# A change to a kernel

A Trainium2 kernel in Tile. Each change is traced through the code before it is run; then its result is given, and at the end why.

## The inputs

From the reference program:

~~~python
kernel_name = 'mk_xattn_ffn_d2_seqx_r4_1d689b'
~~~

The reference program's inputs, by name, type and shape:

~~~text
x: float32 [4, 1024, 256]
ctx_1024: float32 [4, 77, 256]
mask_BxSxS2_ff0: float32 [4, 1024, 77]
L0_xattn_Wq: float32 [256, 256]
L0_xattn_bq: float32 [256]
L0_xattn_Wk: float32 [256, 256]
L0_xattn_bk: float32 [256]
L0_xattn_Wv: float32 [256, 256]
L0_xattn_bv: float32 [256]
L0_xattn_Wo: float32 [256, 256]
L0_xattn_bo: float32 [256]
L0_ffn_proj_w: float32 [6, 256]
L0_ffn_anchors: float32 [6, 6]
L0_ffn_routing_temp: float32 []
L0_ffn_w1: float32 [6, 256, 128]
L0_ffn_w2: float32 [6, 128, 256]
L1_xattn_w_q: float32 [256, 256]
L1_xattn_w_kv: float32 [256, 32]
L1_xattn_w_concat: float32 [256, 256]
L1_ffn_w1: float32 [256, 1024]
L1_ffn_b1: float32 [1024]
L1_ffn_w2: float32 [1024, 256]
L1_ffn_b2: float32 [256]
~~~

## The kernel

This version passes the check below. Parts that the changes do not touch are left out, as marked.

~~~python
from contextlib import ExitStack
import concourse.bass as bass
import concourse.tile as tile
from concourse import mybir
from concourse.masks import make_identity
from concourse._compat import with_exitstack
F32 = mybir.dt.float32
F32R = mybir.dt.float32r
F16 = mybir.dt.float16
I32 = mybir.dt.int32
I16 = mybir.dt.int16
AF = mybir.ActivationFunctionType
ALU = mybir.AluOpType
AX = mybir.AxisListType
PSUM = bass.MemoryType.PSUM
DRAM = bass.MemoryType.DRAM
NB = 8
TB = 512
T = 77
MAGIC = 1.5 * 2.0 ** 15
PSB, EB, STB, QB, NUM, HL, XN = 3, 4, 4, 1, 2, 3, 1
KK, GB, HB, HLB, WB, LAG = 3, 3, 4, 4, 2, 2
def general(tc, x, ctxt, mask, Wq, bq, Wk, bk, Wv, bv, Wo, bo,
            proj_w, anchors, temp, f0w1, f0w2, w_q, w_kv, w_cat, f1w1, f1b1, f1w2, f1b2, out):
    nc = tc.nc
    V, S, G, PE, SP = nc.vector, nc.scalar, nc.gpsimd, nc.tensor, nc.sync
    es = ExitStack()
    wp = es.enter_context(tc.tile_pool(name="gen_w", bufs=1))
    p = es.enter_context(tc.tile_pool(name="gen", bufs=1))
    ps = es.enter_context(tc.tile_pool(name="gen_ps", bufs=1, space=PSUM))
# ... lines 31 to 33 left out
    id_ = wp.tile([128, 128], F32, name="g_id")
    make_identity(nc, id_)
    def bank(name, bufs=2):
        return ps.tile([128, 512], F32, name=name, tag="b", bufs=4)
    def rows(src, n, name):
        t = wp.tile([128, n], F32, name=name)
        SP.dma_start(out=t, in_=bass.AP(src.tensor, src.offset, [[0, 128], [1, n]]))
        return t
    def chunks(W, cols, name):
        t = wp.tile([128, W.shape[0] // 128, cols], F32, name=name)
        SP.dma_start(out=t, in_=W.rearrange("(c p) f -> p c f", p=128))
        return t
    def transposed(W, name):
        raw = p.tile([128, 2, 256], F32, name=name + "_r", tag="raw")
        SP.dma_start(out=raw, in_=W.rearrange("(c p) i -> p c i", p=128))
        t = wp.tile([128, 2, 256], F32, name=name)
        for i in range(2):
            pt = bank("g_wT")
            for o in range(2):
                PE.transpose(pt[:, o * 128:o * 128 + 128], raw[:, o, i * 128:i * 128 + 128], id_)
            V.tensor_copy(t[:, i, :], pt[:, 0:256])
        return t
# ... lines 56 to 59 left out
    for i in range(2):
        t = wp.tile([128, 2, 256], F32, name=f"g_kv{i}")
        for c in range(2):
            V.tensor_copy(t[:, c, :].rearrange("p (h d) -> p h d", d=16),
                          kvr[:, c, 16 * i:16 * i + 16][:, None, :].to_broadcast([128, 16, 16]))
        kv1.append(t)
    e1 = wp.tile([128, 2, 6, 128], F32, name="g_e1")
    for e in range(6):
# ... lines 68 to 72 left out
    an, tp = rows(anchors.rearrange("e d -> (e d)"), 36, "g_an"), rows(temp, 1, "g_tp")
    V.tensor_scalar(tp, tp, 0.1, None, ALU.max)
    V.reciprocal(tp, tp)
    V.tensor_scalar(tp, tp, 0.5, None, ALU.mult)
    pw = wp.tile([6, 256], F32, name="g_pw")
    SP.dma_start(out=pw, in_=proj_w)
    pj = wp.tile([128, 2, 6], F32, name="g_pj")
# ... lines 80 to 83 left out
    mlt = wp.tile([128, 6, 6], F32, name="g_mlt")
    G.memset(mlt, 1.0)
    G.affine_select(out=mlt, in_=mlt, compare_op=ALU.is_gt, fill=0.0, base=0, pattern=[[1, 6], [-1, 6]], channel_multiplier=0)
    thr = wp.tile([128, 6], F32, name="g_thr")
    for e in range(6):
        G.memset(thr[:, e:e + 1], float(e - 3))
    hm8 = wp.tile([128, 8], F32, name="g_hm8")
# ... lines 91 to 93 left out
    qtr = wp.tile([128, 1], F32, name="g_qtr")
    V.memset(qtr, 0.25)
    def norm(src):
        st = p.tile([128, 6], F32, name="g_st", tag="st")
        mv = p.tile([128, 2], F32, name="g_mv", tag="mv")
        V.bn_stats(st, src)
        V.bn_aggr(mv, st)
        v = p.tile([128, 1], F32, name="g_v", tag="v")
        y = p.tile([128, 1], F32, name="g_y", tag="y")
        t = p.tile([128, 1], F32, name="g_t", tag="t")
# ... lines 104 to 110 left out
        xn = p.tile([128, 256], F32, name="g_xn", tag="xn")
        V.tensor_scalar(xn, src, mv[:, 0:1], y[:, 0:1], ALU.subtract, ALU.mult)
        return turn(xn, 2)
    def turn(src, n, rows_=128):
        t = p.tile([128, n, 128], F32, name="g_T", tag=f"T{n}", bufs=2)
        for lo in range(0, n, 4):
            m = min(4, n - lo)
            pt = bank("g_Tp")
            for c in range(m):
                PE.transpose(pt[:, c * 128:c * 128 + rows_], src[:, (lo + c) * 128:(lo + c) * 128 + 128], id_[:rows_, :rows_])
            V.tensor_copy(t[:, lo:lo + m, 0:rows_], pt.rearrange("p (c r) -> p c r", r=128)[:, 0:m, 0:rows_])
        return t
    def product(o, xT, n, W):
        for c in range(n):
            PE.matmul(o, xT(c), W(c), start=(c == 0), stop=(c == n - 1))
    def attention(X, cT, it, wq, wk_, wv_, wo, bias, masked):
        xT = norm(X)
        q = p.tile([128, 256], F32, name="g_q", tag="q")
        pq = bank("g_pq")
        product(pq[:, 0:256], lambda c: xT[:, c, :], 2, lambda c: wq[:, c, :])
        k = p.tile([T, 256], F32, name="g_k", tag="k")
        pk = bank("g_pk")
        product(pk[0:T, 0:256], lambda c: cT[:, c, 0:T], 2, lambda c: wk_[:, c, :])
        v = p.tile([T, 256], F32, name="g_v2", tag="v2")
        pv = bank("g_pv")
        product(pv[0:T, 0:256], lambda c: cT[:, c, 0:T], 2, lambda c: wv_[:, c, :])
        if bias:
            V.tensor_tensor(q, pq[:, 0:256], bq_b, ALU.add)
            V.tensor_tensor(k, pk[0:T, 0:256], bk_b[0:T], ALU.add)
            V.tensor_tensor(v, pv[0:T, 0:256], bv_b[0:T], ALU.add)
        else:
            V.tensor_copy(q, pq[:, 0:256])
            V.tensor_copy(k, pk[0:T, 0:256])
# ... lines 144 to 146 left out
        s = p.tile([128, 16, T], F32, name="g_s", tag="s")
        if masked:
            mk = p.tile([128, T], F32, name="g_mk", tag="mk")
            SP.dma_start(out=mk, in_=mt[bass.ds(it, 1)].rearrange("o p k -> (o p) k"))
        for c in range(2):
            km = p.tile([128, 8, T], F32, name="g_km", tag="km")
            V.tensor_tensor(km, kT[:, c, 0:T][:, None, :].to_broadcast([128, 8, T]),
                            hm8[:, :, None].to_broadcast([128, 8, T]), ALU.mult)
            for j in range(2):
# ... lines 156 to 159 left out
                if masked:
                    V.scalar_tensor_tensor(o, pr, 0.25, mk[:, None, :].to_broadcast([128, 4, T]), ALU.mult, ALU.add)
                else:
                    V.tensor_scalar(o, pr, 0.25, None, ALU.mult)
        m = p.tile([128, 16], F32, name="g_m", tag="m")
        V.tensor_reduce(m, s, AX.X, ALU.max)
        V.tensor_tensor(s, s, m[:, :, None].to_broadcast([128, 16, T]), ALU.subtract)
        S.activation(s, s, AF.Exp)
        V.tensor_reduce(m, s, AX.X, ALU.add)
        V.reciprocal(m, m)
        V.tensor_tensor(s, s, m[:, :, None].to_broadcast([128, 16, T]), ALU.mult)
        po = bank("g_po")
        for h0 in range(0, 16, 4):
# ... lines 173 to 175 left out
            sT = p.tile([T, 512], F32, name="g_sT", tag="sT")
# ... lines 177 to 180 left out
        a = p.tile([128, 256], F32, name="g_a", tag="xn")
# ... lines 182 to 185 left out
        if bias:
            t = p.tile([128, 256], F32, name="g_ob", tag="q")
            V.tensor_tensor(t, pr[:, 0:256], bo_b, ALU.add)
            V.tensor_tensor(X, X, t, ALU.add)
        else:
            V.tensor_tensor(X, X, pr[:, 0:256], ALU.add)
    def experts(X):
# ... lines 193 to 195 left out
        q = p.tile([128, 6], F32, name="g_rq", tag="rq")
        S.activation(q, pz[:, 0:6], AF.Tanh, scale=1.0 / 0.3)
        A = p.tile([128, 6, 6], F32, name="g_rA", tag="rA")
        l, r1, r2, sel = (p.tile([128, 6], F32, name="g_r" + n, tag="r" + n) for n in ("l", "1", "2", "s"))
# ... lines 200 to 210 left out
        s = p.tile([128, 1], F32, name="g_rsum", tag="rsum")
# ... lines 212 to 216 left out
        for e in range(6):
            ph = bank("g_ph")
            product(ph[:, 0:128], lambda c: e1[:, c, e, :], 2, lambda c: xT[:, c, :])
            g = p.tile([128, 128], F32, name="g_g", tag="g")
            S.activation(g, ph[:, 0:128], AF.Gelu_apprx_tanh)
            po = bank("g_pe")
            PE.matmul(po[:, 0:256], g, e2[:, e, :], start=True, stop=True)
            V.scalar_tensor_tensor(X, po[:, 0:256], l[:, e:e + 1], X, ALU.mult, ALU.add)
    def fix(z, n):
        s = p.tile([128, n], F32, name="g_f1", tag="f1")
        r = p.tile([128, n], F32, name="g_f2", tag="f2")
        V.tensor_scalar(s, z, 0.0, None, ALU.is_ge)
        V.tensor_scalar(s, s, 65536.0, 32768.0, ALU.mult, ALU.subtract)
        V.tensor_tensor(r, z, s, ALU.add)
        V.tensor_tensor(r, r, s, ALU.subtract)
        V.tensor_tensor(r, r, z, ALU.subtract)
        V.tensor_tensor(s, z, z, ALU.mult)
        V.tensor_scalar(s, s, 2.0 ** 30, None, ALU.is_lt)
        V.tensor_tensor(r, r, s, ALU.mult)
        V.tensor_tensor(z, z, r, ALU.add)
    def piecewise(z, n):
        c = p.tile([128, n], F32, name="g_c", tag="c")
        V.tensor_scalar(c, z, 4.0, -4.0, ALU.min, ALU.max)
        k = p.tile([128, n], I16, name="g_ki", tag="ki")
        kl = p.tile([128, n], I16, name="g_kl", tag="kl")
        V.tensor_scalar(k, c, 256.0, None, ALU.mult)
        V.tensor_scalar(kl, k, -64, None, ALU.bitwise_and)
        V.tensor_scalar(k, k, 63, None, ALU.bitwise_and)
        g0 = p.tile([128, n], F32, name="g_g0", tag="f1")
        g1 = p.tile([128, n], F32, name="g_g1", tag="f2")
        S.activation(g0, kl, AF.Gelu, scale=1.0 / 256)
        S.activation(g1, kl, AF.Gelu, bias=qtr[:, 0:1], scale=1.0 / 256)
        V.tensor_tensor(g1, g1, g0, ALU.subtract)
        V.scalar_tensor_tensor(g1, k, 1.0 / 64, g1, ALU.mult, ALU.mult)
        V.tensor_tensor(g0, g0, g1, ALU.add)
        V.tensor_tensor(c, z, c, ALU.is_equal)
        V.tensor_tensor(g0, g0, c, ALU.mult)
        V.scalar_tensor_tensor(z, z, 4.0, z, ALU.is_gt, ALU.mult)
        V.tensor_tensor(z, z, g0, ALU.add)
    def dense(X):
        xT = norm(X)
        h = p.tile([128, 1024], F32, name="g_h", tag="h")
        for j in range(2):
            ph = bank("g_ph1")
            product(ph, lambda c: xT[:, c, :], 2, lambda c: u1[:, c, 512 * j:512 * j + 512])
            V.tensor_tensor(h[:, 512 * j:512 * j + 512], ph, b1[:, 512 * j:512 * j + 512], ALU.add)
        for j in range(2):
            z = h[:, 512 * j:512 * j + 512]
# ... lines 265 to 270 left out
        y = p.tile([128, 256], F32, name="g_yo", tag="xn")
# ... lines 272 to 274 left out
    with tc.For_i(0, 32, 1) as it:
        X = p.tile([128, 256], F32, name="g_X", tag="X")
        SP.dma_start(out=X, in_=xt[bass.ds(it, 1)].rearrange("o p d -> (o p) d"))
        cx = p.tile([T, 256], F32, name="g_cx", tag="cx")
        SP.dma_start(out=cx, in_=ctxt[bass.ds(it // 8, 1)].rearrange("o p d -> (o p) d"))
        cT = p.tile([128, 2, 128], F32, name="g_cT", tag="cT")
# ... lines 281 to 292 left out
):
    nc = tc.nc
    V, S, G, PE, SP = nc.vector, nc.scalar, nc.gpsimd, nc.tensor, nc.sync
    const = ctx.enter_context(tc.tile_pool(name="const", bufs=1))
    dr = ctx.enter_context(tc.tile_pool(name="dr", bufs=2, space=DRAM))
    work = ExitStack()
    ps = work.enter_context(tc.tile_pool(name="ps", bufs=1, space=PSUM))
    setup = ExitStack()
    su = setup.enter_context(tc.tile_pool(name="su", bufs=1))
    xf = x.rearrange("b n d -> (b n) d").rearrange("(t p) d -> p t d", p=128)
    of = out.rearrange("b n d -> (b n) d").rearrange("(t p) d -> p t d", p=128)
    def bank(name):
        return ps.tile([128, 512], F32, name=name, tag="b", bufs=PSB)
    ident = const.tile([128, 128], F32, name="ident")
    make_identity(nc, ident)
    xs = const.tile([128, 32, 256], F32, name="xs")
    bad = const.tile([128, 24], F32, name="bad")
    V.memset(bad, 0.0)
    def load_x(b):
        SP.dma_start(out=xs[:, 4 * b:4 * b + 4, :], in_=xf[:, 4 * b:4 * b + 4, :])
    def col_vec(src, n, name):
        t = const.tile([128, n], F32, name=name)
        SP.dma_start(out=t, in_=src.rearrange("(c p) -> p c", p=128))
        return t
    def row_bcast(src, parts, n, name, pool):
        t = pool.tile([parts, n], F32, name=name)
        SP.dma_start(out=t, in_=src[None, :].to_broadcast([parts, n]))
        return t
    PERM = [(0, 0, 0, 48), (0, 48, 192, 16), (0, 64, 48, 48), (0, 112, 208, 16),
            (1, 0, 96, 48), (1, 48, 224, 16), (1, 64, 144, 48), (1, 112, 240, 16)]
    def raw_of(W, name):
        raw = su.tile([128, 2, 256], F32, name=name + "_raw")
        SP.dma_start(out=raw, in_=W.rearrange("(c p) i -> p c i", p=128))
        return raw
    def turned(raw, name):
        for ic in range(2):
            pt = bank(name + "_pt")
            for oc in range(2):
                PE.transpose(pt[:, oc * 128:oc * 128 + 128], raw[:, oc, ic * 128:ic * 128 + 128], ident)
            yield ic, pt[:, 0:256]
    cx = su.tile([77, 4, 256], F32, name="cx")
    SP.dma_start(out=cx, in_=ctxt.rearrange("b t d -> t b d"))
    load_x(0)
    rawk, rawq, rawv = raw_of(Wk, "Wk"), raw_of(Wq, "Wq"), raw_of(Wv, "Wv")
    bkc = col_vec(bk, 2, "bkc")
    bqc = col_vec(bq, 2, "bqc")
    bv_b = row_bcast(bv, 77, 256, "bv_b", su)
    load_x(1)
    rawo = raw_of(Wo, "Wo")
    bo_b = row_bcast(bo, 128, 256, "bo_b", const)
    ctxT = const.tile([128, 2, 308], F32, name="ctxT")
# ... lines 344 to 348 left out
    WkT = su.tile([128, 2, 256], F32, name="WkT")
    for ic, pt in turned(rawk, "Wk"):
        S.copy(WkT[:, ic, :], pt)
    selneg = su.tile([16, 11, 128], F32, name="selneg")
# ... lines 353 to 360 left out
    Kst = [const.tile([112, 11, 128], F16, name=f"Kst{i}") for i in range(2)]
    Vst = [const.tile([128, 11, 64], F32, name=f"Vst{i}") for i in range(2)]
    Kmx = [const.tile([128, 2, 308], F16, name=f"Kmx{i}") for i in range(2)]
    ones = const.tile([128, 2], F32, name="ones")
    G.memset(ones, 1.0)
    dens = su.tile([128, 4], F32, name="dens")
    def rows_one(dst, lo, hi):
        G.tensor_copy(dst, ones[:, 0:1])
        G.affine_select(out=dst, in_=dst, compare_op=ALU.is_ge, fill=0.0, base=-lo,
                        pattern=[[0, 1]], channel_multiplier=1)
        G.affine_select(out=dst, in_=dst, compare_op=ALU.is_ge, fill=0.0, base=hi,
                        pattern=[[0, 1]], channel_multiplier=-1)
# ... lines 373 to 376 left out
    hm = const.tile([128, 4], F32, name="hm")
    hm2 = su.tile([128, 4], F32, name="hm2")
# ... lines 379 to 390 left out
    KV = {}
    def kv_k(L, pool, tag, WkT, bkc):
        KD = dr.tile([256, 3, 308], F16, name=f"KD{L}", tag="KD", bufs=2)
        KH = pool.tile([128, 2, 308], F16, name=f"KH{L}", **tag)
        KL = pool.tile([128, 2, 308], F16, name=f"KL{L}", **tag)
        for m in range(2):
# ... lines 397 to 399 left out
            kf = pool.tile([128, 308], F32, name="kf", **tag)
            if bkc is not None:
                V.tensor_scalar(kf, pk[:, 0:308], bkc[:, m:m + 1], 16.0, ALU.add, ALU.mult)
            else:
                V.tensor_scalar(kf, pk[:, 0:308], 16.0, None, ALU.mult)
            V.tensor_copy(KH[:, m, :], kf)
            V.tensor_tensor(KL[:, m, :], kf, KH[:, m, :], ALU.subtract)
            V.tensor_reduce(bad[:, 4 * L + m:4 * L + m + 1], kf, AX.X, ALU.max, apply_absolute_value=True)
        V.tensor_scalar(bad[:, 4 * L:4 * L + 2], bad[:, 4 * L:4 * L + 2], 16.0 * 24.0, None, ALU.is_ge)
        kv = KD.rearrange("(c p) s n -> p c s n", p=128)
# ... lines 410 to 413 left out
    def kv_v(L, pool, tag, WvT, bv_b):
        VD = dr.tile([4, 77, 256], F32, name=f"VD{L}", tag="VD", bufs=2)
        for b in range(4):
# ... lines 417 to 419 left out
            vs = pool.tile([77, 256], F32, name="vs", **tag)
            if bv_b is not None:
                V.tensor_tensor(vs, pv[0:77, 0:256], bv_b, ALU.add)
            else:
                V.tensor_copy(vs, pv[0:77, 0:256])
            SP.dma_start(out=VD[b], in_=vs)
        KV["V", L] = VD
    kv_k(0, su, {}, WkT, bkc)
    def split_T(raw, name, tag, scale):
        h = const.tile([128, 2, 256], F32R, name=name + "_h", tag=tag + "_h")
        l = const.tile([128, 2, 256], F32R, name=name + "_l", tag=tag + "_l")
        for ic, pt in turned(raw, name):
            S.activation(h[:, ic, :], pt, AF.Copy, scale=scale)
            V.scalar_tensor_tensor(l[:, ic, :], pt, scale, h[:, ic, :], ALU.mult, ALU.subtract)
        return h, l
    WA = {}
    V.tensor_scalar(bqc, bqc, 4.0, None, ALU.mult)
    WA["q", 0] = split_T(rawq, "Wq", "wq", 4.0)
    WvT = su.tile([128, 2, 256], F32, name="WvT")
# ... lines 439 to 441 left out
    rp = su.tile([128, 2, 256], F32, name="Wo_rp")
# ... lines 443 to 445 left out
    for c in range(2):
        sq = su.tile([128, 256], F32, name=f"sqq{c}")
        S.activation(sq, rawq[:, c, :], AF.Square)
        V.tensor_reduce(bad[:, 2 + c:3 + c], sq, AX.X, ALU.add)
    def norm_bad(dst, b, limit, scale, n):
        t = const.tile([128, n], F32, name="nbt", tag=f"nbt{n}")
        if b is None:
            V.tensor_scalar(dst, dst, (limit / 16.2 * scale) ** 2, None, ALU.is_ge)
            return
        u = const.tile([128, n], F32, name="nbu", tag=f"nbu{n}")
        V.tensor_scalar(t, b, -1.0, limit, ALU.mult, ALU.add)
        V.tensor_scalar(u, b, limit, None, ALU.add)
        V.tensor_tensor(t, t, u, ALU.min)
        V.tensor_scalar(t, t, 0.0, 1.0 / 16.2 * scale, ALU.max, ALU.mult)
        V.tensor_tensor(t, t, t, ALU.mult)
        V.tensor_tensor(dst, dst, t, ALU.is_ge)
    bqr = const.tile([128, 2], F32, name="bqr")
# ... lines 463 to 465 left out
    mp = work.enter_context(tc.tile_pool(name="mp", bufs=1))
    def mt(shape, dt, name, tag, bufs):
        return mp.tile(shape, dt, name=name, tag=tag, bufs=bufs)
    def parts(raws, h, l, scale=None):
        for load, reg in raws:
            sh = list(reg(h).shape)
            raw = mt(sh, F32, "raw", "kk", KK)
            load(raw)
            if scale:
                G.tensor_scalar(raw, raw, scale, None, ALU.mult)
            G.tensor_copy(reg(h), raw)
            G.tensor_tensor(reg(l), raw, reg(h), ALU.subtract)
            yield raw
    def pair(shape, name, tag):
        return tuple(const.tile(shape, F32R, name=f"{name}_{k}", tag=f"{tag}_{k}") for k in "hl")
    def run_all(g):
        for _ in g:
            pass
    def load_rows(W, rows, cols, name, tag):
        C = rows // 128
        h, l = pair([128, C, cols], name, tag)
        Wr = W.rearrange("(c p) f -> p c f", p=128)
        step, w = max(1, 512 // cols), min(512, cols)
        run_all(parts([(lambda raw, c=c, o=o: SP.dma_start(out=raw, in_=Wr[:, c:c + step, o:o + w]),
                        lambda t, c=c, o=o: t[:, c:c + step, o:o + w])
                       for o in range(0, cols, w) for c in range(0, C, step)], h, l))
        return h, l
    def one_row():
        one2 = const.tile([128, 2], F32R, name="one2")
        V.tensor_copy(one2, ones)
        return one2
    def square_sum(raws, widths):
# ... lines 498 to 505 left out
        for m in range(n // 128):
            for i, q in enumerate(sqs):
                PE.matmul(pn[:, 2 * m:2 * m + 2], q[:, m * 128:m * 128 + 128], WA["one2"], start=(i == 0), stop=(i == len(sqs) - 1))
        return pn[:, 0:2 * (n // 128)].rearrange("p (m k) -> p m k", k=2)[:, :, 0]
    def ln_xn(b, norm):
# ... lines 511 to 525 left out
        xn = mt([128, 4, 256], F32, "xn", "xn", XN)
        nm = mt([128, 4], F32, "nm", "nm", 3)
        if norm == "act":
            V.scalar_tensor_tensor(nm, mv[:, :, 0], -1.0, y, ALU.mult, ALU.mult)
        elif norm == "pool":
            V.tensor_scalar(nm, mv[:, :, 0], -1.0, None, ALU.mult)
        for t in range(4):
            src = xs[:, 4 * b + t, :]
            if norm == "act":
                S.activation(xn[:, t, :], src, AF.Identity, bias=nm[:, t:t + 1], scale=y[:, t:t + 1])
            elif norm == "pool":
                G.tensor_scalar(xn[:, t, :], src, nm[:, t:t + 1], y[:, t:t + 1], ALU.add, ALU.mult)
            else:
                V.tensor_scalar(xn[:, t, :], src, mv[:, t, 0:1], y[:, t:t + 1], ALU.subtract, ALU.mult)
        return xn
    def xT_of(xn):
        xh = mt([128, 2, 512], F32R, "xh", "hl_h", HL)
        xl = mt([128, 2, 512], F32R, "xl", "hl_l", HL)
        for c in range(2):
            pt = bank("xT_pt")
            for t in range(4):
                PE.transpose(pt[:, t * 128:t * 128 + 128], xn[:, t, c * 128:c * 128 + 128], ident)
            S.copy(xh[:, c, :], pt)
            V.tensor_tensor(xl[:, c, :], pt, xh[:, c, :], ALU.subtract)
        return xh, xl
    def mm3(o, Wh, Wl, xh, xl, n):
        k = 0
        for c in range(n):
            for a, b in ((Wh, xh), (Wl, xh), (Wh, xl)):
                PE.matmul(o, a(c), b(c), start=(k == 0), stop=(k == 3 * n - 1))
                k += 1
    R = {}
    def prep_batch(n):
        L, b = divmod(n, 4)
        K, Vt, M = Kst[n % 2], Vst[n % 2], Kmx[n % 2]
        KD, VD = KV["K", L], KV["V", L]
        KDf = KD.rearrange("r s n -> (r s) n")
        def src(row, n, c0, w):
            return bass.AP(KDf.tensor, KDf.offset + row * 308 + b * 77 + c0, [[308, 48], [144 * 308, n], [1, w]])
        KHb = mt([128, 2, 77], F16, "KHb", "KHb", 1)
        SP.dma_start(out=KHb, in_=KD.rearrange("(c p) s n -> p c s n", p=128)[:, :, 0, b * 77:b * 77 + 77])
        SP.dma_start(out=K[0:48, 0:5, 0:77], in_=src(0, 5, 0, 77))
        SP.dma_start(out=K[48:96, 0:5, 77:128], in_=src(48, 5, 0, 51))
        SP.dma_start(out=K[0:48, 6:11, 0:26], in_=src(48, 5, 51, 26))
        SP.dma_start(out=K[48:96, 6:11, 26:103], in_=src(96, 5, 0, 77))
        SP.dma_start(out=K[48:96, 5, 0:77], in_=KDf[720:768, b * 77:b * 77 + 77])
        Vv = VD[b]
        Vg = Vv[:, 0:240].rearrange("t (g r) -> t g r", r=48)
        SP.dma_start(out=Vt[0:77, 0:5, 0:16], in_=Vg[:, :, 0:16])
        SP.dma_start(out=Vt[77:128, 0:5, 16:32], in_=Vg[0:51, :, 16:32])
        SP.dma_start(out=Vt[0:26, 6:11, 16:32], in_=Vg[51:77, :, 16:32])
        SP.dma_start(out=Vt[26:103, 6:11, 32:48], in_=Vg[:, :, 32:48])
        SP.dma_start(out=Vt[0:77, 5, 16:32], in_=Vv[:, 240:256])
        for c in range(2):
            G.tensor_tensor(
                M[:, c, :].rearrange("p (j t) -> p j t", t=77),
                KHb[:, c, :][:, None, :].to_broadcast([128, 4, 77]),
                hm[:, :, None].to_broadcast([128, 4, 77]), ALU.mult)
    def s0(i):
        b = i % 8
        R["xn", i] = ln_xn(b, "pool")
        if i < 8:
            for t in range(4):
                G.tensor_tensor(xs[:, 4 * b + t, :], xs[:, 4 * b + t, :], bo_b, ALU.add)
    def s1a(i):
        R["xT", i] = xT_of(R.pop(("xn", i)))
    def s1b(i, m):
        WqH, WqL = WA["q", i // 8]
        xh, xl = R["xT", i]
        if m == 0:
            R["q", i] = mt([128, 2, 2, 512], F16, "q", "q", QB)
        q = R["q", i]
        pq = bank("pq")
        mm3(pq, lambda c: WqH[:, c, m * 128:m * 128 + 128], lambda c: WqL[:, c, m * 128:m * 128 + 128],
            lambda c: xh[:, c, :], lambda c: xl[:, c, :], 2)
        if i < 8:
            S.activation(q[:, m, 0, :], pq, AF.Identity, bias=bqc[:, m:m + 1])
            V.scalar_tensor_tensor(q[:, m, 1, :], pq, bqc[:, m:m + 1], q[:, m, 0, :], ALU.add, ALU.subtract)
        else:
            S.copy(q[:, m, 0, :], pq)
            V.tensor_tensor(q[:, m, 1, :], pq, q[:, m, 0, :], ALU.subtract)
        if m == 1:
            R.pop(("xT", i))
            qd = dr.tile([256, 3, 512], F16, name="qd", tag="qd", bufs=2)
            qv = qd.rearrange("(c p) s n -> p c s n", p=128)
            SP.dma_start(out=qv[:, :, 0:2, :], in_=q)
            SP.dma_start(out=qv[:, :, 2, :], in_=q[:, :, 0, :])
            st2, stA, stB = (mt([112, 4, 512], F16, n, "st", STB) for n in ("st2", "stA", "stB"))
            def rd(dst, row, step, n):
                SP.dma_start(out=dst, in_=bass.AP(qd.tensor, qd.offset + row * 512, [[512, 96], [step * 512, n], [1, 512]]))
            rd(st2[0:96, 0:2, :], 12 * 48, 96, 2)
            rd(st2[0:96, 2, :], 13 * 48, 0, 1)
            rd(stA[0:96], 0, 144, 4)
            rd(stB[0:96], 48, 144, 4)
            R["st", i] = st2, stA, stB
            R["mx", i] = mt([128, 4, 16], F32, "mx", "mx", 2)
    def s2(i, t):
        M = Kmx[(i // 2) % 2]
        mx = R["mx", i]
        for c in range(2):
            for j in range(2):
                pm = bank("pm")
                PE.matmul(pm[:, 0:308], R["q", i][64 * j:64 * j + 64, c, 0, t * 128:t * 128 + 128], M[64 * j:64 * j + 64, c, :], start=True, stop=True)
                V.tensor_reduce(mx[:, t, c * 8 + j * 4:c * 8 + j * 4 + 4], pm[:, 0:308].rearrange("p (h t) -> p h t", t=77), AX.X, ALU.max)
        if t == 3:
            pmT = bank("pmT")
            for k in range(4):
                PE.transpose(pmT[0:16, k * 128:k * 128 + 128], mx[:, k, :], ident)
            mT = mt([16, 512], F16, "mT", "mT", 1)
            S.activation(mT, pmT[0:16, :], AF.Copy, scale=1.0 / 16)
            for t_, n in zip(R["st", i], (3, 4, 4)):
                SP.dma_start(out=t_[96:112, 0:n], in_=mT[:, None, :].to_broadcast([16, n, 512]))
            R.pop(("q", i))
            R.pop(("mx", i))
    def s3_slots(i):
        K, Vt = Kst[(i // 2) % 2], Vst[(i // 2) % 2]
        order = [(g, k) for g in (2, 0, 1) for k in range(2)]
        E = {}
        def scores(g, k):
            st2, stA, stB = R["st", i]
            idx = (2 * g, 2 * g + 1) if k == 0 else ((6 + 2 * g, 7 + 2 * g) if g < 2 else (10,))
            es = []
            for j, n in enumerate(idx):
                sc = ps.tile([128, 512], F32, name="sc", tag="sc", bufs=2)
                e = mt([128, 512], F32, "e", "e", EB)
                PE.matmul(sc, K[:, n, :], (st2[:, (n - 4) % 4, :] if g == 2 else stA[:, n, :] if k == 0 else stB[:, n - 6, :]), start=True, stop=True)
                S.activation(e, sc, AF.Exp, scale=1.0 / 256)
                es.append(e)
            E[g, k] = es, idx
        def av(g, k):
            es, idx = E.pop((g, k))
            if k == 0:
                R["av", i] = ps.tile([128, 512], F32, name="av", tag="av", bufs=1)
            o = R["av", i]
            for j, n in enumerate(idx):
                PE.matmul(o[64 * j:64 * j + 64, :], Vt[:, n, :], es[j],
                          start=(k == 0), stop=(k == 1 or (g == 2 and j == 1)), skip_group_check=True)
            if k == 1:
                o = R.pop(("av", i))
                if g == 2:
                    R["dd", i] = dr.tile([8, 2, 512], F32, name="dd", tag="dd", bufs=2)
                    R["a2", i] = mt([128, 512], F32, "a2", "a2", 1)
                    S.copy(R["a2", i], o)
                    R["num", i] = mt([128, 2, 512], F32, "num", "num", NUM)
                    dd = R["dd", i]
                    SP.dma_start(out=dd[3], in_=R["a2", i][48:50])
                    SP.dma_start(out=dd[7], in_=R["a2", i][63:65])
                else:
                    num = R["num", i]
                    S.copy(num[:, g, :], o)
                if g == 1:
                    R.pop(("st", i))
                    tail(i)
        def unit(k):
            def f():
                if k < 6:
                    scores(*order[k])
                if k > 0:
                    av(*order[k - 1])
            return f
        return [unit(k) for k in range(7)]
    def tail(i):
        num, a2, dd = R["num", i], R.pop(("a2", i)), R.pop(("dd", i))
        SP.dma_start(out=dd[0:3], in_=num[48:51])
        SP.dma_start(out=dd[4:7], in_=num[112:115])
        rc = mt([128, 64], F32, "rc", "rc", 2)
        SP.dma_start(out=rc, in_=dd.rearrange("h c (j n) -> (h c j) n", n=64))
        R["rc", i] = rc
        for c, r, f in ((0, 48, 0), (0, 112, 16), (1, 48, 32), (1, 112, 80)):
            SP.dma_start(out=num[r:r + 16, c, :], in_=a2[f:f + 16, :])
    def tail2(i):
        rc = R.pop(("rc", i))
        V.reciprocal(rc, rc)
        rd = dr.tile([8, 2, 512], F32, name="rd", tag="rd", bufs=2)
        SP.dma_start(out=rd.rearrange("h c (j n) -> (h c j) n", n=64), in_=rc)
        rb = mt([128, 2, 512], F32, "rb", "rb", 1)
        SP.dma_start(out=rb, in_=bass.AP(rd.tensor, rd.offset, [[1024, 8], [0, 16], [1, 1024]]))
        R["rb", i] = rb
    def s4a(i):
        num, rb = R.pop(("num", i)), R.pop(("rb", i))
        ah = mt([128, 2, 512], F32R, "ah", "hl_h", HL)
        al = mt([128, 2, 512], F32R, "al", "hl_l", HL)
        for c in range(2):
            G.tensor_tensor(num[:, c, :], num[:, c, :], rb[:, c, :], ALU.mult)
            S.copy(ah[:, c, :], num[:, c, :])
            G.tensor_tensor(al[:, c, :], num[:, c, :], ah[:, c, :], ALU.subtract)
        R["a", i] = ah, al
    def s4b(i, tp):
        WoH, WoL = WA["o", i // 8]
        ah, al = R["a", i]
        b = i % 8
        po = bank("po")
        for k in range(2):
            t = 2 * tp + k
            mm3(po[:, k * 256:k * 256 + 256],
                lambda c: ah[:, c, t * 128:t * 128 + 128], lambda c: al[:, c, t * 128:t * 128 + 128],
                lambda c: WoH[:, c, :], lambda c: WoL[:, c, :], 2)
        xr = xs[:, 4 * b + 2 * tp:4 * b + 2 * tp + 2, :]
        V.tensor_tensor(xr, xr, po.rearrange("p (k d) -> p k d", k=2), ALU.add)
        if tp == 1:
            R.pop(("a", i))
    F = {}
    def router_a(j):
        xh, xl = F["xT", j]
        pz = bank("pz")
        mm3(pz, lambda c: F["ph"][:, c, :], lambda c: F["pl"][:, c, :], lambda c: xh[:, c, :], lambda c: xl[:, c, :], 2)
        zt = mt([6, 512], F32, "zt", "g", GB)
        S.activation(zt, pz[0:6, :], AF.Tanh, scale=1.0 / 0.3)
        pq = bank("pzT")
        for t in range(4):
            PE.transpose(pq[:, 6 * t:6 * t + 6], zt[:, t * 128:t * 128 + 128], ident[:6, :6])
        qs = mt([128, 4, 6], F32, "qs", "qs", 2)
        V.tensor_copy(qs, pq[:, 0:24].rearrange("p (t d) -> p t d", d=6))
        F["qs", j] = qs
    def router_b(j):
        qs = F.pop(("qs", j))
        A = mt([128, 4, 6, 6], F32, "rA", "rA", 1)
# ... lines 743 to 754 left out
        V.tensor_tensor(r1, r1, r2, ALU.subtract)
        sel = mt([128, 4, 6], F32, "rsel", "rsel", 2)
        V.tensor_tensor(sel, r1, F["thr"][:, None, :].to_broadcast([128, 4, 6]), ALU.is_lt)
        V.tensor_tensor(r2, sel, l, ALU.mult)
        s = mt([128, 4], F32, "rs", "rs", 2)
        V.tensor_reduce(s, r2, AX.X, ALU.add)
        V.scalar_tensor_tensor(l, s[:, :, None].to_broadcast([128, 4, 6]), -0.5, l, ALU.mult, ALU.add)
        th = mt([128, 4, 6], F32, "rth", "rth", 2)
        S.activation(th, l, AF.Tanh)
        V.tensor_scalar(th, th, 0.5, 0.5, ALU.mult, ALU.add)
        w = mt([128, 6, 4], F32, "rw", "rw", 2)
        V.tensor_tensor(w.rearrange("p e t -> p t e"), th, sel, ALU.mult)
        pw = bank("pwT")
        PE.transpose(pw[0:24, 0:128], w.rearrange("p e t -> p (e t)"), ident)
        wT = mt([24, 128], F32, "wT", "wT", 2)
        V.tensor_copy(wT, pw[0:24, 0:128])
        wd = dr.tile([24, 128], F32, name="wd", tag="wd", bufs=3)
        SP.dma_start(out=wd, in_=wT)
        F["wd", j] = wd
    def gates(j, ep):
        t = mt([128, 2, 512], F32, "wb", "wb", WB)
        wd = F["wd", j]
        SP.dma_start(out=t, in_=bass.AP(wd.tensor, wd.offset + 1024 * ep, [[0, 128], [1, 1024]]))
        F["wb", j, ep] = t
    def h0(j, e):
        w1h, w1l = F["w1", 0]
        xh, xl = F["xT", j]
        ph = bank("ph")
        mm3(ph, lambda c: w1h[:, c, e, :], lambda c: w1l[:, c, e, :], lambda c: xh[:, c, :], lambda c: xl[:, c, :], 2)
        g = mt([128, 512], F32, "g", "g", GB)
        S.activation(g, ph, AF.Gelu_apprx_tanh)
        (G if e % 3 == 2 else V).tensor_tensor(g, g, F["wb", j, e // 2][:, e % 2, :], ALU.mult)
        a = mt([128, 512], F32R, "h_h", "h", HB)
        l = mt([128, 512], F32R, "h_l", "hl", HLB)
        S.copy(a, g)
        (G if e % 3 == 1 else V).tensor_tensor(l, g, a, ALU.subtract)
        F["h", j, e] = a, l
    def acc_of(j):
        return [ps.tile([128, 512], F32, name="acc", tag="acc", bufs=2) for _ in range(2)]
    def o0(j, e):
        w2h, w2l = F["w2", 0]
        a, l = F.pop(("h", j, e))
        if e == 0:
            F["acc", j] = acc_of(j)
        for tp in range(2):
            for k in range(2):
                t = 2 * tp + k
                o = F["acc", j][tp][:, k * 256:k * 256 + 256]
                for n, (p, w) in enumerate(((a, w2h), (l, w2h), (a, w2l))):
                    PE.matmul(o, p[:, t * 128:t * 128 + 128], w[:, e, :], start=(e == 0 and n == 0 and k == 0),
                              stop=(e == 5 and n == 2), skip_group_check=True)
        if e == 5:
            for tp, po in enumerate(F.pop(("acc", j))):
                xr = xs[:, 4 * (j % 8) + 2 * tp:4 * (j % 8) + 2 * tp + 2, :]
                V.tensor_tensor(xr, xr, po.rearrange("p (k d) -> p k d", k=2), ALU.add)
    def h1(j, f):
        w1h, w1l = F["w1", 1]
        xh, xl = F["xT", j]
        ph = bank("ph1")
        mm3(ph, lambda c: w1h[:, c, f * 128:f * 128 + 128], lambda c: w1l[:, c, f * 128:f * 128 + 128],
            lambda c: xh[:, c, :], lambda c: xl[:, c, :], 2)
        kk = mt([128, 2, 512], I16, "kk", "kk", KK)
        k, kl = kk[:, 0, :], kk[:, 1, :]
        S.activation(k, ph, AF.Identity, bias=F["b1"][:, f:f + 1], scale=256.0)
        V.tensor_scalar(kl, k, -64, None, ALU.bitwise_and)
        V.tensor_scalar(k, k, 63, None, ALU.bitwise_and)
        g0 = mt([128, 512], F32, "g0", "g", GB)
        g1 = mt([128, 512], F32, "g1", "hl", HLB)
        S.activation(g0, kl, AF.Gelu, scale=1.0 / 256)
        S.activation(g1, kl, AF.Gelu, bias=F["qtr"][:, 0:1], scale=1.0 / 256)
        G.tensor_tensor(g1, g1, g0, ALU.subtract)
        V.scalar_tensor_tensor(g1, k, 1.0 / 64, g1, ALU.mult, ALU.mult)
        (G if f % 2 else V).tensor_tensor(g0, g0, g1, ALU.add)
        y = mt([128, 512], F32R, "y", "h", HB)
        V.tensor_scalar(y, g0, MAGIC, MAGIC, ALU.add, ALU.subtract)
        F["h", j, f] = y
    def o1(j, f):
        w2h, w2l = F["w2", 1]
        y = F.pop(("h", j, f))
        if f == 0:
            F["acc", j] = acc_of(j)
        for tp in range(2):
            if f == 0:
                PE.matmul(F["acc", j][tp], F["one"], F["b2"], start=True, stop=False, skip_group_check=True)
            for k in range(2):
                t = 2 * tp + k
                o = F["acc", j][tp][:, k * 256:k * 256 + 256]
                for n, w in enumerate((w2h, w2l)):
                    PE.matmul(o, y[:, t * 128:t * 128 + 128], w[:, f, :], start=False, stop=(f == 7 and n == 1), skip_group_check=True)
        if f == 7:
            for tp, po in enumerate(F.pop(("acc", j))):
                r = mt([128, 512], F32, "r", "g", GB)
                S.activation(r, po, AF.Identity, bias=F["mg"][:, 0:1])
                t0 = 4 * (j % 8) + 2 * tp
                xr = xs[:, t0:t0 + 2, :]
                V.scalar_tensor_tensor(xr, r.rearrange("p (k d) -> p k d", k=2), MAGIC, xr, ALU.subtract, ALU.add)
                SP.dma_start(out=of[:, t0:t0 + 2, :], in_=xr)
    granules = [(j, e) for j in range(16) for e in range(6 if j < 8 else 8)]
    first = {}
    for n, (j, e) in enumerate(granules):
        first.setdefault(j, n)
    def granule(n):
        if n < len(granules):
            j, e = granules[n]
            if j < 8:
                h0(j, e)
                if e == 1:
                    gates(j, 2)
            else:
                h1(j, e)
        m = n - LAG
        if m >= 0:
            j, e = granules[m]
            (o0 if j < 8 else o1)(j, e)
    def prologue(j):
        def ln():
            F["xn", j] = ln_xn(j % 8, "act")
        def xt():
            F["xT", j] = xT_of(F.pop(("xn", j)))
        r = [ln, xt]
        if j < 8:
            r += [lambda: router_a(j), lambda: router_b(j), lambda: [gates(j, ep) for ep in range(2)]]
        return r
    def load_f0w1():
        h, l = pair([128, 2, 6, 128], "f0w1", "fw1")
        run_all(parts([(lambda raw, e=e: [SP.dma_start(out=raw[:, :, k, :], in_=f0w1[e + k].rearrange("(c p) h -> p c h", p=128)) for k in range(2)],
                        lambda t, e=e: t[:, :, e:e + 2, :]) for e in range(0, 6, 2)], h, l))
        F["w1", 0] = h, l
    def load_f0w2():
        F["w2", 0] = load_rows(f0w2.rearrange("e h d -> (e h) d"), 768, 256, "f0w2", "fw2")
    def load_router():
        pw = mt([6, 256], F32, "pw", "mT", 1)
        SP.dma_start(out=pw, in_=proj_w)
        ph = const.tile([128, 2, 128], F32R, name="pjh")
        pl = const.tile([128, 2, 128], F32R, name="pjl")
        G.memset(ph.bitcast(F32), 0.0)
        G.memset(pl.bitcast(F32), 0.0)
        for c in range(2):
            pt = bank("pj_pt")
            PE.transpose(pt[:, 0:6], pw[:, c * 128:c * 128 + 128], ident[:6, :6])
            V.tensor_copy(ph[:, c, 0:6], pt[:, 0:6])
            V.tensor_tensor(pl[:, c, 0:6], pt[:, 0:6], ph[:, c, 0:6], ALU.subtract)
        an = const.tile([128, 36], F32, name="an")
        SP.dma_start(out=an, in_=anchors.rearrange("e d -> (e d)")[None, :].to_broadcast([128, 36]))
        tp = const.tile([128, 1], F32, name="tp")
        SP.dma_start(out=tp, in_=bass.AP(temp.tensor, temp.offset, [[0, 128], [1, 1]]))
        V.tensor_scalar(tp, tp, 0.1, None, ALU.max)
        V.reciprocal(tp, tp)
        V.tensor_scalar(tp, tp, 0.5, None, ALU.mult)
        mlt = const.tile([128, 6, 6], F32, name="mlt")
        G.memset(mlt, 1.0)
        G.affine_select(out=mlt, in_=mlt, compare_op=ALU.is_gt, fill=0.0, base=0, pattern=[[1, 6], [-1, 6]], channel_multiplier=0)
        thr = const.tile([128, 6], F32, name="thr")
        for e in range(6):
            G.memset(thr[:, e:e + 1], float(e - 3))
        F.update(ph=ph, pl=pl, an=an, tp=tp, mlt=mlt, thr=thr)
    def load_kv1():
        kvr = mt([128, 2, 32], F32, "kvr", "rc", 2)
        SP.dma_start(out=kvr, in_=w_kv.rearrange("(c p) f -> p c f", p=128))
        kvw = []
        for i in range(2):
            dst = mt([128, 2, 256], F32, f"kvw{i}", "kk", KK)
            kvw.append(dst)
            for c in range(2):
                G.tensor_copy(dst[:, c, :].rearrange("p (h d) -> p h d", d=16),
                              kvr[:, c, 16 * i:16 * i + 16][:, None, :].to_broadcast([128, 16, 16]))
        kv_k(1, mp, dict(tag="e", bufs=EB), kvw[0], None)
        kv_v(1, mp, dict(tag="e", bufs=EB), kvw[1], None)
    def load_wq1():
        WA["one2"] = one_row()
        h, l = pair([128, 2, 256], "wq1", "wq")
        for raw in parts([(lambda raw: SP.dma_start(out=raw, in_=w_q.rearrange("(c p) f -> p c f", p=128)), lambda t: t)], h, l, 4.0):
            V.tensor_copy(bad[:, 6:8], square_sum([raw], 256))
            norm_bad(bad[:, 6:8], None, 32.0, 4.0, 2)
        WA["q", 1] = h, l
    def load_wo1():
        h, l = pair([128, 2, 256], "wc1", "wo")
        run_all(parts([(lambda raw: [SP.dma_start(out=raw[r:r + m, pc, :], in_=w_cat[f:f + m, :]) for pc, r, f, m in PERM], lambda t: t)], h, l))
        WA["o", 1] = h, l
    def load_f1w1():
# ... lines 935 to 943 left out
        b1s = const.tile([128, 8], F32, name="b1s")
        V.tensor_scalar(b1s, b1, 256.0, None, ALU.mult)
        qtr = const.tile([128, 1], F32, name="qtr")
        V.memset(qtr, 0.25)
        mg = const.tile([128, 1], F32, name="mg")
        V.memset(mg, MAGIC)
        F.update(b1=b1s, qtr=qtr, mg=mg)
    def load_f1w2():
        F["w2", 1] = load_rows(f1w2, 1024, 256, "f1w2", "fw2")
    def load_b2():
        b2r = mt([33, 512], F32, "b2r", "g", GB)
        b2t = const.tile([33, 512], F32R, name="b2t")
        one = const.tile([33, 128], F32R, name="one")
        of1 = mt([33, 128], F32, "of1", "hl", HLB)
        V.memset(of1, 1.0)
        V.tensor_copy(one, of1)
        V.memset(b2r, 0.0)
        for r in (0, 32):
            SP.dma_start(out=b2r[r:r + 1, :], in_=bass.AP(f1b2.tensor, f1b2.offset, [[0, 1], [0, 2], [1, 256]]))
        V.tensor_copy(b2t, b2r)
        V.tensor_tensor(b2t[32:33], b2r[32:33], b2t[32:33], ALU.subtract)
        F.update(one=one, b2=b2t)
    def check_mask():
        mv = mask.rearrange("b n t -> (b n t)").rearrange("(p k) -> p k", p=128)
        for k in range(3):
            n = min(1024, 2464 - 1024 * k)
            t = mt([128, 1024], F32, "mk", "wb", WB)
            SP.dma_start(out=t[:, 0:n], in_=mv[:, 1024 * k:1024 * k + n])
            V.tensor_reduce(bad[:, 16 + k:17 + k], t[:, 0:n], AX.X, ALU.max, apply_absolute_value=True)
        V.tensor_scalar(bad[:, 16:19], bad[:, 16:19], 0.0, None, ALU.not_equal)
    def make_flag():
        m = const.tile([128, 1], F32, name="badm")
        V.tensor_reduce(m, bad, AX.X, ALU.max)
        pf = bank("pf")
        PE.transpose(pf[0:1, 0:128], m, ident)
        f = const.tile([1, 1], F32, name="flag")
        V.tensor_reduce(f, pf[0:1, 0:128], AX.X, ALU.max)
        fi = const.tile([1, 1], I32, name="flagi")
        V.tensor_scalar(fi, f, 0.0, None, ALU.not_equal)
        F["flag"] = fi
    LATER = {-1: [lambda: load_x(2)], 0: [load_f0w1, lambda: load_x(3)], 1: [load_router, load_f0w2, lambda: load_x(4)],
             2: [lambda: load_x(5), check_mask], 3: [lambda: load_x(6)], 4: [lambda: load_x(7)], 5: [load_kv1], 6: [load_wq1], 8: [load_wo1, load_b2],
             10: [load_f1w1, load_f1w2], 14: [make_flag]}
    def merged(a, f):
        n = len(a) + len(f)
        ia = jf = 0
        for k in range(n):
            if jf >= len(f) or (ia < len(a) and ia * len(f) <= jf * len(a)):
                a[ia]()
                ia += 1
            else:
                f[jf]()
                jf += 1
    prep_batch(0)
    s0(0)
    s1a(0)
    s1b(0, 0)
    s1b(0, 1)
    s0(1)
    for t in range(4):
        s2(0, t)
    for f in LATER.get(-1, ()):
        f()
    for s in range(0, 19):
        side = [[] for _ in range(7)]
        if s + 1 < 16:
            side[0].append(lambda: s1a(s + 1))
            side[1].append(lambda: s1b(s + 1, 0))
            side[2].append(lambda: s1b(s + 1, 1))
            for t in range(4):
                side[3 + t].append(lambda t=t: s2(s + 1, t))
        if s + 2 < 16:
            side[4].append(lambda: s0(s + 2))
        if 0 <= s - 1 < 16:
            side[1].append(lambda: tail2(s - 1))
            side[3].append(lambda: s4a(s - 1))
            side[4].append(lambda: s4b(s - 1, 0))
            side[5].append(lambda: s4b(s - 1, 1))
        A = []
        main = s3_slots(s) if s < 16 else []
        for k in range(7):
            if main:
                A.append(main[k])
            A += side[k]
        fl = []
        j = s - 3
        if 0 <= j < 16:
            fl = [lambda n=n: granule(n) for n in range(first[j], first[j] + (6 if j < 8 else 8))]
        pl = prologue(s - 2) if 0 <= s - 2 < 16 else []
        fm = []
        for k in range(max(len(fl), len(pl) + 1)):
            if k < len(fl):
                fm.append(fl[k])
            if 1 <= k <= len(pl):
                fm.append(pl[k - 1])
        merged(A, fm)
        for f in LATER.get(s, ()):
            f()
        if s % 2 == 1 and (s + 3) // 2 < 8:
            prep_batch((s + 3) // 2)
        if s == 0:
            prep_batch(1)
    for n in range(len(granules), len(granules) + LAG):
        granule(n)
    flag = F["flag"]
    work.close()
    rv = nc.values_load(flag, min_val=0, max_val=1, skip_runtime_bounds_check_because="it is 0 or 1")
    with tc.If(rv != 0):
        general(tc, x, ctxt, mask, Wq, bq, Wk, bk, Wv, bv, Wo, bo,
                proj_w, anchors, temp, f0w1, f0w2, w_q, w_kv, w_cat, f1w1, f1b1, f1w2, f1b2, out)
_INS = ['x', 'ctx_1024', 'mask_BxSxS2_ff0', 'L0_xattn_Wq', 'L0_xattn_bq', 'L0_xattn_Wk', 'L0_xattn_bk', 'L0_xattn_Wv',
        'L0_xattn_bv', 'L0_xattn_Wo', 'L0_xattn_bo', 'L0_ffn_proj_w', 'L0_ffn_anchors', 'L0_ffn_routing_temp',
        'L0_ffn_w1', 'L0_ffn_w2', 'L1_xattn_w_q', 'L1_xattn_w_kv', 'L1_xattn_w_concat', 'L1_ffn_w1', 'L1_ffn_b1',
        'L1_ffn_w2', 'L1_ffn_b2']
_OUTS = [((4, 1024, 256), 'float32')]
def kernel(**inputs):
    import numpy as _np
    import concourse.bacc as _bacc
    import concourse.tile as _tile
    from concourse import mybir as _mybir
    from concourse.bass_utils import run_bass_kernel_spmd as _run
    nc = _bacc.Bacc("TRN2", target_bir_lowering=False, num_devices=1)
    arrays, args = {}, []
    for name in _INS:
        a = _np.ascontiguousarray(inputs[name])
        if a.ndim == 0:
            a = a.reshape(1)
        arrays[f"in_{name}_dram"] = a
        args.append(nc.dram_tensor(f"in_{name}_dram", a.shape, _mybir.dt.from_np(a.dtype), kind="ExternalInput").ap())
    for i, (shape, dtype) in enumerate(_OUTS):
        dt = _mybir.dt.from_np(_np.dtype(dtype))
        args.append(nc.dram_tensor(f"out_{i}_dram", shape, dt, kind="ExternalOutput").ap())
    with _tile.TileContext(nc, schedule_with_timeline_sim=True) as tc:
        block_kernel(tc, *args)
    r = _run(nc, [arrays], core_ids=[0])
    got = tuple(r.results[0][f"out_{i}_dram"] for i in range(len(_OUTS)))
    return got[0]
~~~

## The check

Each version is built for the chip and then run in the instruction-level simulator with its race detector on. The run must end, and the outputs must be finite and agree with the reference within bounds. A version can fail by a data race, a semaphore race, a deadlock, NaN or inf, wrong values, a read of memory that it has not written, or a refusal by the build. The simulator fills memory that was never written with NaN and refuses most reads of bytes that still belong to an earlier tile. Tile gives a tile its slot at its first write; tiles of one tag take their slots in the order in which the code first writes them, while other ready work may be reordered; a deadlock over slots is found when the kernel is built.

## Change 1, to the kernel above

~~~diff
--- before.py
+++ after.py
@@ -554,6 +554,12 @@
             for a, b in ((Wh, xh), (Wl, xh), (Wh, xl)):
                 PE.matmul(o, a(c), b(c), start=(k == 0), stop=(k == 3 * n - 1))
                 k += 1
+    last_table = [None]
+    def table(ins):
+        if last_table[0] is not None:
+            tc.add_manual_dep(ins.ins, last_table[0].ins.name,
+                              mybir.DependencyInfo(mybir.DependencyClass.NoSync, mybir.DependencyReason.DATA))
+        last_table[0] = ins
     R = {}
     def prep_batch(n):
         L, b = divmod(n, 4)
@@ -649,7 +655,7 @@
                 sc = ps.tile([128, 512], F32, name="sc", tag="sc", bufs=2)
                 e = mt([128, 512], F32, "e", "e", EB)
                 PE.matmul(sc, K[:, n, :], (st2[:, (n - 4) % 4, :] if g == 2 else stA[:, n, :] if k == 0 else stB[:, n - 6, :]), start=True, stop=True)
-                S.activation(e, sc, AF.Exp, scale=1.0 / 256)
+                table(S.activation(e, sc, AF.Exp, scale=1.0 / 256))
                 es.append(e)
             E[g, k] = es, idx
         def av(g, k):
@@ -782,7 +788,7 @@
         ph = bank("ph")
         mm3(ph, lambda c: w1h[:, c, e, :], lambda c: w1l[:, c, e, :], lambda c: xh[:, c, :], lambda c: xl[:, c, :], 2)
         g = mt([128, 512], F32, "g", "g", GB)
-        S.activation(g, ph, AF.Gelu_apprx_tanh)
+        table(S.activation(g, ph, AF.Gelu_apprx_tanh))
         (G if e % 3 == 2 else V).tensor_tensor(g, g, F["wb", j, e // 2][:, e % 2, :], ALU.mult)
         a = mt([128, 512], F32R, "h_h", "h", HB)
         l = mt([128, 512], F32R, "h_l", "hl", HLB)
@@ -820,8 +826,8 @@
         V.tensor_scalar(k, k, 63, None, ALU.bitwise_and)
         g0 = mt([128, 512], F32, "g0", "g", GB)
         g1 = mt([128, 512], F32, "g1", "hl", HLB)
-        S.activation(g0, kl, AF.Gelu, scale=1.0 / 256)
-        S.activation(g1, kl, AF.Gelu, bias=F["qtr"][:, 0:1], scale=1.0 / 256)
+        table(S.activation(g0, kl, AF.Gelu, scale=1.0 / 256))
+        table(S.activation(g1, kl, AF.Gelu, bias=F["qtr"][:, 0:1], scale=1.0 / 256))
         G.tensor_tensor(g1, g1, g0, ALU.subtract)
         V.scalar_tensor_tensor(g1, k, 1.0 / 64, g1, ALU.mult, ALU.mult)
         (G if f % 2 else V).tensor_tensor(g0, g0, g1, ALU.add)
@@ -981,9 +987,9 @@
         fi = const.tile([1, 1], I32, name="flagi")
         V.tensor_scalar(fi, f, 0.0, None, ALU.not_equal)
         F["flag"] = fi
-    LATER = {-1: [lambda: load_x(2)], 0: [load_f0w1, lambda: load_x(3)], 1: [load_router, load_f0w2, lambda: load_x(4)],
-             2: [lambda: load_x(5), check_mask], 3: [lambda: load_x(6)], 4: [lambda: load_x(7)], 5: [load_kv1], 6: [load_wq1], 8: [load_wo1, load_b2],
-             10: [load_f1w1, load_f1w2], 14: [make_flag]}
+    LATER = {-1: [lambda: load_x(2)], 0: [load_f0w1, lambda: load_x(3), load_router], 1: [load_f0w2, lambda: load_x(4), check_mask],
+             2: [lambda: load_x(5)], 3: [lambda: load_x(6)], 4: [lambda: load_x(7)], 5: [load_kv1], 6: [load_wq1], 8: [load_wo1, load_b2],
+             9: [load_f1w1, load_f1w2], 13: [make_flag]}
     def merged(a, f):
         n = len(a) + len(f)
         ia = jf = 0
@@ -1004,39 +1010,35 @@
         s2(0, t)
     for f in LATER.get(-1, ()):
         f()
-    for s in range(0, 19):
+    for s in range(0, 18):
         side = [[] for _ in range(7)]
         if s + 1 < 16:
             side[0].append(lambda: s1a(s + 1))
-            side[1].append(lambda: s1b(s + 1, 0))
-            side[2].append(lambda: s1b(s + 1, 1))
-            for t in range(4):
-                side[3 + t].append(lambda t=t: s2(s + 1, t))
-        if s + 2 < 16:
-            side[4].append(lambda: s0(s + 2))
+            side[2].append(lambda: s1b(s + 1, 0))
+            side[4].append(lambda: s1b(s + 1, 1))
         if 0 <= s - 1 < 16:
-            side[1].append(lambda: tail2(s - 1))
-            side[3].append(lambda: s4a(s - 1))
-            side[4].append(lambda: s4b(s - 1, 0))
-            side[5].append(lambda: s4b(s - 1, 1))
-        A = []
+            side[1].append(lambda: s4b(s - 1, 0))
+            side[3].append(lambda: s4b(s - 1, 1))
         main = s3_slots(s) if s < 16 else []
         for k in range(7):
             if main:
-                A.append(main[k])
-            A += side[k]
-        fl = []
-        j = s - 3
-        if 0 <= j < 16:
-            fl = [lambda n=n: granule(n) for n in range(first[j], first[j] + (6 if j < 8 else 8))]
-        pl = prologue(s - 2) if 0 <= s - 2 < 16 else []
-        fm = []
-        for k in range(max(len(fl), len(pl) + 1)):
-            if k < len(fl):
-                fm.append(fl[k])
-            if 1 <= k <= len(pl):
-                fm.append(pl[k - 1])
-        merged(A, fm)
+                main[k]()
+            for f in side[k]:
+                f()
+        j = s - 2
+        fl = [lambda n=n: granule(n) for n in range(first[j], first[j] + (6 if j < 8 else 8))] if 0 <= j < 16 else []
+        A = []
+        if s + 1 < 16:
+            A += [lambda t=t: s2(s + 1, t) for t in range(4)]
+        if s < 16:
+            A.insert(2, lambda: tail2(s))
+        if s + 2 < 16:
+            A.append(lambda: s0(s + 2))
+        if 0 <= s - 1 < 16:
+            A += prologue(s - 1)
+        if s < 16:
+            A.insert(max(0, len(A) - 2), lambda: s4a(s))
+        merged(A, fl)
         for f in LATER.get(s, ()):
             f()
         if s % 2 == 1 and (s + 3) // 2 < 8:
~~~

### Trace

1. The hunks in order.
 - After `mm3`, `table(ins)` is added. It gives each listed ACT instruction a NoSync edge to the previous one.
 - The Exp in `scores`, the Gelu_apprx_tanh in `h0` and the two Gelus in `h1` are wrapped in `table`. Operands, tags and shapes are unchanged.
 - `LATER`: `load_router` moves to s=0, `check_mask` to s=1, `load_f1w1`/`load_f1w2` to s=9 and `make_flag` to s=13.
 - The main loop runs s = 0..17. `s1a(s+1)`, `s1b(s+1, ·)` and `s4b(s-1, ·)` stay among the slots of `s3_slots(s)`. Then `s2(s+1, ·)`, `tail2(s)`, `s0(s+2)`, `prologue(s-1)` and `s4a(s)` are merged with the granules of j = s-2. The tags reordered include `xn`, `hl_h`/`hl_l`, `b`, `kk`, `g`, `wb`, `num`, `rb`.

2. The `table` edges. Each call points at the wrapped instruction issued earlier in the code, all on ScalarE, whose queue the Trainium skill's PSUM page gives as strict FIFO. If `ins` is the dependent side, the chain follows code order and adds no backward edge by itself. The call passes no `reason`; whether the builder demands one is not shown, so nothing rests on it.

3. Do the dictionary keys exist when they are read? `main[6]` of s3(s) ends in `tail(s)`, which sets `R["rc", s]`, so `tail2(s)` later in the same s finds it. `s4a(s)` comes after `tail2(s)` in A and finds `R["rb", s]` and `R["num", s]`. `s4b(s-1, ·)` pops `R["a", s-1]`, set one iteration before. `prologue(s-1)` follows both halves of `s4b(s-1, ·)`, so its `xs` is updated. Granules of j = s-2 read `F["xT", s-2]`, set at iteration s-1. At s=17, j=15 is served; at s=16, `prologue(15)` runs. No key is missing.

4. The moved loads. `load_router` at s=0 precedes `router_a(0)` at s=1. `load_f0w1` at s=0 and `load_f0w2` at s=1 precede `h0(0,0)` at s=2. `load_f1w2` at s=9 is traced before `o0(7,4)` and `o0(7,5)`, which the lag of 2 puts at s=10. Its writes into `fw2` wait for those readers. At s=10, `h1(8,0)` would wait for a `kk` slot, but `o0(7,4)` needs only the already started `acc` pair and h tiles from s=9, so it can go ahead. No cycle is seen there. The interior of `load_f1w1` is partly left out. `check_mask` takes `wb` slots while `gates(0,0)` and `gates(0,1)` hold two of four; the three mask tiles pass through the other two.

5. Tag `xn`, one slot. The constants line ends `... = 3, 4, 4, 1, 2, 3, 1`, so XN = 1, and the diff leaves it alone. The printed tail of `ln_xn` has `xn = mt([128, 4, 256], F32, "xn", "xn", XN)` for every caller. There are two callers: `R["xn", i] = ln_xn(b, "pool")` in `s0`, and `F["xn", j] = ln_xn(j % 8, "act")` in `prologue`. The readers are the transposes of `xT_of`, in `s1a` and in `xt`.

 First trips: the preamble runs s0(0), s1a(0), s0(1). At s=0, `s1a(1)` reads xn(1), then `s0(2)` writes the slot. There is no prologue, since s-1 = -1. At s=1, `s1a(2)` frees it.

 Now A at s=1. `A += [s2(2,0..3)]`, and `A.insert(2, tail2(1))` makes five entries. `s0(3)` is appended at index 5. `A += prologue(0)` puts `ln` at 6, `xt` at 7, `router_a` at 8, `router_b` at 9, the gates at 10. `s4a(1)` enters at 11-2 = 9. fl is empty because j = -1, so `merged(A, [])` runs A in that order.

 So the code order on tag `xn` is: xn of R(3), written by Pool in `s0(3)`; then xn of F(0), written by ACT in `ln`. The only transposes reading R(3) are in `s1a(3)`, called at s=2, after `xt` of prologue(0). Can the slot be freed in time by reordering?

6. Following that question. F(0)'s first write needs the slot, hence R(3)'s release, hence the eight transposes of `s1a(3)`. Those write `pt = bank("xT_pt")`, tag `b`, PSB = 3. `xt` of prologue(0) also takes two `bank("xT_pt")` tiles, earlier in the code. Tiles of one tag are first written in code order, so the `b` tiles of `s1a(3)` cannot be first written before those of `xt`. The `b` tiles of `xt` are first written by `PE.transpose(pt[...], xn[:, t, ...], ident)`, which reads F(0).

 The circle: F(0) write -> release of R(3) -> `s1a(3)` transposes -> `b` order after the `xt` transposes -> F(0) written. Independent work reordered elsewhere cannot break it, since each arc is a data read, the single slot, or the tag order. `hl_h` repeats the order: xh of `xt` precedes xh of `s1a(3)`.

7. Does the old order contain the same circle? At old s=2, `prologue(0)` is the whole of fm and A has 7 slots plus its sides. `merged` takes `main[0]`, then `ln`, then A[1] = `s1a(3)`, and `xt` only later. F(0)'s write waits for `s1a(3)`, whose banks precede those of `xt`, so it resolves. `s0(4)` comes later and waits for `xt`. In the new order `s0(s+2)` sits immediately before `ln`, with its reader a whole iteration away. That difference is real, and it recurs for every s from 1 to 13, so no schedule avoids it.

8. Remaining places, briefly. `num` has two slots: num(s) is created in the g == 2 branch of s3(s) and last read in `s4a(s)` of the same iteration, so two suffice. `rb` has one slot, written by `tail2(s)` and read by `s4a(s)` before `tail2(s+1)`. `acc` holds two tiles for one j; the old pair is released by `o0(j,5)`, or by `o1(j,7)` from j = 8, before the next j takes it. None of these fails before step 6.

9. Weighing. The moved stages keep their data order, and the new edges run forward if read as written. The single `xn` slot is taken by s0(3) before prologue(0) has used it, and the tag-`b` order prevents its reader from running early. This is certain on every schedule and is met while slots are allocated. The forecast is a deadlock over slots, found at build.

Verdict before the run: it deadlocks (chance of passing: 4 in 100).

### Result

The version deadlocked.

~~~text
DeadlockException: Deadlock detected!
Tile xn_1056 (needed by I-1059, InstActivation from kernel.py::535) is waiting for a slot of tag 'xn' (without tag= or offset=, a tile's tag is its name) of pool 'mp' (bufs=1); all of that tag's slots are held by xn_1017.
If the tiles on a line above must be live at the same time, raise bufs= for their tag or give some of them another tag.
  line 1078, in kernel: with _tile.TileContext(nc, schedule_with_timeline_sim=True) as tc:
~~~

## Trying a fix

Steps 5 to 7 found this fault. I-1059, the InstActivation first writing xn_1056, fits prologue(0)'s `ln`; xn_1017, holding the one slot, fits `s0(3)`. The repair must call `s0(s + 2)` after prologue(s-1)'s `xt`; this needs no second `xn` buffer.

~~~diff
--- before.py
+++ after.py
@@ -1033,10 +1033,10 @@
         if s < 16:
             A.insert(2, lambda: tail2(s))
-        if s + 2 < 16:
-            A.append(lambda: s0(s + 2))
         if 0 <= s - 1 < 16:
             A += prologue(s - 1)
         if s < 16:
             A.insert(max(0, len(A) - 2), lambda: s4a(s))
+        if s + 2 < 16:
+            A.append(lambda: s0(s + 2))
         merged(A, fl)
         for f in LATER.get(s, ()):
~~~

Each iteration now uses `xn` in the order `s1a(s+1)` reads, `ln` writes, `xt` reads, `s0(s+2)` writes, so one slot suffices. `s4a(s)` still follows `tail2(s)`, at s=0 too, where it lands at index 3. Tag `hl_h` peaks at its three slots, `st` at four and `wb` at three of four. The early `load_f1w2` and the left-out lines carry the remaining risk; a pass is likely. Chance of passing: 86 in 100.

The patched version passed the check.

The pass confirms that moving `s0(s + 2)` behind `prologue(s - 1)` and `s4a(s)` cures the fault; the patched version was not run on a chip. Change 1 otherwise stays, and `s0(s + 2)` gives up its earlier place. The try's "`wb` at three of four" is false: `WB` is 2. Its "must" is too strict: the message also offers more slots, and `XN` = 2 was not tried. The pass does not prove the `table` edges or the moved loads singly.

## Why change 1 failed

The rule that decides is that, when all slots of a tag are held, the release of at least one holder must not depend on the tile that waits for a slot. The one slot comes from `XN` in the code, and the order of the tag `b` tiles from the check. In the original kernel `merged` placed `s1a(3)` before `xt`, so the holder's reader was not behind the waiter's reader.

On a chip. The build stops while the instructions are being ordered, so no program exists and nothing reaches a chip.

The trace in hindsight. The forecast was right; steps 5 and 6 decided it. Step 4 is false in "hold two of four" and in "pass through the other two": the constants give `WB` = 2, so `gates(0,0)` and `gates(0,1)` hold both slots at s=1, and the first mask tile waits until `h0(0,1)`, the last reader of `gates(0,0)`, has run. The patched version keeps that place of `check_mask` and passes, so it causes no failure. The counts in steps 5 and 7 hold: eleven entries before `s4a(1)` enters at 9, and s from 1 to 13. The pass also settles the doubt in step 2 about the missing `reason`: the build accepts the call without it. Step 4 left the interior of `load_f1w1` open. Step 7 is false in "immediately before `ln`" for s from 9 to 13: there `prologue(s - 1)` has only two entries, so `s4a(s)` enters between `s0(s + 2)` and `ln`; `s0(s + 2)` still precedes `ln`, and the circle remains.

To carry over. When a change reorders pipeline stages that share a tag whose slots can all be held at once, list that tag's tiles in code order and check that the last use of at least one holder is not forced behind the first write of the tile that waits, whether by data or by another shared tag, such as a PSUM bank tag.
